# A change to a kernel

A Trainium2 kernel in raw Bass. Each change is traced through the code before it is run; then its result is given, and at the end why.

## The inputs

From the reference program:

~~~python
kernel_name = 'mk_sandwich_d2_jaxref_r8_5d4d50'
~~~

The reference program's inputs, by name, type and shape:

~~~text
L0_attn_x: float32 [1, 2048, 128]
L0_attn_W_in: float32 [128, 1056]
L0_attn_A_log: float32 [32]
L0_attn_dt_bias: float32 [32]
L0_attn_B_norm_bias: float32 [1, 64]
L0_attn_C_norm_bias: float32 [1, 64]
L0_attn_W_out: float32 [256, 128]
L0_ffn_w1_w: float32 [512, 128]
L0_ffn_w1_s: float32 [512]
L0_ffn_w2_w: float32 [512, 128]
L0_ffn_w2_s: float32 [512]
L0_ffn_h1_w: float32 [512, 512]
L0_ffn_h1_s: float32 [512]
L0_ffn_h2_w: float32 [512, 512]
L0_ffn_h2_s: float32 [512]
L0_ffn_w3_w: float32 [128, 512]
L0_ffn_w3_s: float32 [128]
L1_attn_Wq: float32 [128, 64]
L1_attn_Wk: float32 [128, 64]
L1_attn_Wv: float32 [128, 128]
L1_ffn_centroids: float32 [8, 128]
L1_ffn_ln_g: float32 [8, 128]
L1_ffn_ln_b: float32 [8, 128]
L1_ffn_w1: float32 [8, 512, 128]
L1_ffn_b1: float32 [8, 512]
L1_ffn_w2: float32 [8, 128, 512]
L1_ffn_b2: float32 [8, 128]
~~~

## The kernel

This version passes the check below. Parts that the changes do not touch are left out, as marked.

~~~python
from contextlib import ExitStack
import concourse.bass as bass
from concourse import mybir
F32 = mybir.dt.float32
F32R = mybir.dt.float32r
U32 = mybir.dt.uint32
I32 = mybir.dt.int32
ALU = mybir.AluOpType
ACT = mybir.ActivationFunctionType
X = mybir.AxisListType.X
P = 128
T = 2048
D = 128
# ... lines 14 to 20 left out
LEV = 7
SCALE = float(N * R) ** -0.5
F = 512
FB = F // P
G = T // F
TG = F // P
# ... lines 27 to 35 left out
PI = 3.141592653589793
TWO_PI_HI = 6.28125
TWO_PI_LO = 2 * PI - TWO_PI_HI
ROUND = 12582912.0
PI_INSIDE = 3.1415925
DT_MIN, DT_MAX = 1e-4, 0.5
LOWEST = -3e38
def tile(t, c):
    return t[:, bass.ds(c, 1), :].rearrange("p a d -> p (a d)")
def cell(t, c):
    return t[:, bass.ds(c, 1)]
def per_row(t, width):
    return t.unsqueeze(2).to_broadcast([t.shape[0], t.shape[1], width])
def last(c, n=NT):
    return isinstance(c, int) and c == n - 1
def tile_pairs(eng, body, n=NT, first=0):
    for c in range(first):
        body(c, c % 2)
    with eng.Fori(first // 2, n // 2 - 1) as i:
        for k in range(2):
            body(2 * i + k, k)
    for k in range(2):
        body(n - 2 + k, k)
def straight(body, n=NT):
    for c in range(n):
        body(c, c % 2)
class Program:
    def __init__(self, nc, inputs, ctx):
        self.nc, self.i, self.ctx, self.sems, self.counts = nc, inputs, ctx, {}, {}
    def sb(self, stack, name, shape):
        return stack.enter_context(self.nc.sbuf_tensor(name, shape, F32))
    def ps(self, stack, name, shape):
        return stack.enter_context(self.nc.psum_tensor(name, shape, F32))
    def sem(self, name):
        if name not in self.sems:
            self.sems[name] = self.ctx.enter_context(self.nc.semaphore(name))
        return self.sems[name]
    def lead(self, eng, *names, n=LEAD):
        for name in names:
            eng.sem_inc(self.sem(name), n)
    def after(self, eng, name, c):
        eng.wait_ge(self.sem(name), c + 1 + LEAD)
    def settled(self, eng, name, c):
        eng.wait_ge(self.sem(name), c + 1 + LEAD)
    def link(self, eng, ins, name, n=1):
        self.counts[name] = self.counts.get(name, 0) + n
        ins.then_inc(self.sem(name), 1)
        eng.wait_ge(self.sem(name), self.counts[name])
    def load(self, eng, name, dst, src):
        eng.dma_start(dst, src).then_inc(self.sem(name), 16)
    def sum_runs(self, v, name, runs):
        for l in range(len(runs) - 1):
            v.wait_ge(self.sem(name), l + 1)
            pairs = runs[l].rearrange("p (a b) h -> p a b h", b=2)
            self.nc.vector.tensor_tensor(runs[l + 1], pairs[:, :, 0, :], pairs[:, :, 1, :], ALU.add).then_inc(self.sem(name), 1)
    def sum_before(self, t, name, bank, runs):
        for l, run in enumerate(runs):
            t.wait_ge(self.sem(name), l + 1)
            later = bank.rearrange("p (a b n h) -> p a b n h", b=2, n=1 << l, h=run.shape[2])[:, :, 1, :, :]
            before = run.rearrange("p (a b) h -> p a b h", b=2)[:, :, 0:1, :]
            ins = self.nc.tensor.matmul(later, self.ones, before.to_broadcast([P, NT >> (l + 1), 1 << l, run.shape[2]]),
                                        start=False, stop=(l == len(runs) - 1))
        return ins
    def variance(self, v, n, name, stats, moments, eps):
        nc, S, half = self.nc, self.sem, self.half(n)
        for c in self.tiles(n):
            ins = nc.vector.bn_aggr(moments[:, c, :], stats[:, c, :])
        if eps is not None:
            self.link(v, ins, "dve_step")
            ins = nc.vector.tensor_tensor(moments[:, half, 1], moments[:, half, 1], eps[:, half], ALU.add)
        ins.then_inc(S(name + "_var"), 1)
    def root_inverse(self, v, n, name, rstd):
        nc, S, half = self.nc, self.sem, self.half(n)
        v.wait_ge(S(name + "_root"), n + 1)
        nc.vector.reciprocal(rstd[:, half], rstd[:, half]).then_inc(S(name + "_rstd"), 1)
        v.wait_ge(S(name + "_rstd"), n + 1)
    def root_act(self, a, n, name, moments, rstd, eps):
        a.wait_ge(self.sem(name + "_var"), n + 1)
# ... lines 114 to 119 stand in the diff
        return range(NT)[self.half(n)]
    def x_stats(self, v, n):
        self.x_variance(v, n)
        self.x_root_inverse(v, n)
    def x_variance(self, v, n):
        self.variance(v, n, "x", self.st_x, self.mom_x, None)
    def x_root_inverse(self, v, n):
        self.root_inverse(v, n, "x", self.rstd)
    def x_stats_act(self, a, n):
        self.root_act(a, n, "x", self.mom_x, self.rstd, None)
    def layer_stats(self, v, n, eps):
        self.layer_variance(v, n, eps)
        self.layer_factors(v, n)
    def layer_variance(self, v, n, eps):
        self.variance(v, n, "layer", self.st, self.mom, eps)
    def layer_factors(self, v, n):
        half = self.half(n)
        self.root_inverse(v, n, "layer", self.rstd_o)
        self.nc.vector.scalar_tensor_tensor(self.shift_o[:, half], self.mom[:, half, 0], -1.0, self.rstd_o[:, half],
                                            ALU.mult, ALU.mult).then_inc(self.sem("layer_stats"), 1)
    def layer_root(self, a, n, eps):
        self.root_act(a, n, "layer", self.mom, self.rstd_o, eps)
    def layer_scaled(self, a, n, some=slice(None)):
        a.wait_ge(self.sem("layer_stats"), n + 1)
        for c in self.tiles(n)[some]:
            self.nc.scalar.activation(self.ao[:, c, :], self.ao[:, c, :], ACT.Identity, scale=self.rstd_o[:, c:c + 1],
                                      bias=self.shift_o[:, c:c + 1]).then_inc(self.sem("layer_scaled"), 1)
    def layer_added(self, g, n):
        for c in self.tiles(n):
            g.wait_ge(self.sem("layer_scaled"), NT * (n // 2) + c + 1)
            self.nc.gpsimd.tensor_tensor(self.x[:, c, :], self.x[:, c, :], self.ao[:, c, :], ALU.add).then_inc(self.sem("x_added"), 1)
        g.wait_ge(self.sem("x_added"), NT * (n // 2) + c + 1)
    def renew(self, v, n, eps=None):
        self.layer_stats(v, n, eps)
        self.row_stats(v, n)
        self.x_stats(v, n + 2)
    def row_stats(self, v, n):
        for c in self.tiles(n):
            v.wait_ge(self.sem("x_added"), NT * (n // 2) + c + 1)
            ins = self.nc.vector.bn_stats(self.st_x[:, c, :], self.x[:, c, :])
        self.link(v, ins, "dve_step")
    def renew_act(self, a, n, eps=None):
        self.layer_root(a, n, eps)
        self.layer_scaled(a, n)
        self.x_stats_act(a, n + 2)
    def normalise(self, src, dst, c):
        return self.nc.vector.tensor_scalar(dst, tile(src, c), self.mom_x[:, bass.ds(c, 1), 0], cell(self.rstd, c),
                                            ALU.subtract, ALU.mult)
def program(nc, inputs, out):
    with ExitStack() as ctx:
        p = Program(nc, inputs, ctx)
        p.x = p.sb(ctx, "x_res", [P, NT, D])
        p.ao = p.sb(ctx, "layer_out", [P, NT, D])
        p.const = p.sb(ctx, "consts", [P, 6, P])
        p.ident, p.ones, p.shift, p.corner, p.mask_ts, p.mask_st = (p.const[:, j, :] for j in range(6))
        p.st_x = p.sb(ctx, "x_row_stats", [P, NT, 6])
        p.mom_x = p.sb(ctx, "x_moments", [P, NT, 2])
        p.rstd = p.sb(ctx, "x_rstd", [P, NT])
        p.st = p.sb(ctx, "layer_row_stats", [P, NT, 6])
        p.mom = p.sb(ctx, "layer_moments", [P, NT, 2])
        p.rstd_o = p.sb(ctx, "layer_rstd", [P, NT])
        p.shift_o = p.sb(ctx, "layer_shift", [P, NT])
        p.eps_rows = p.sb(ctx, "layer_eps", [P, NT])
# ... lines 183 to 188 stand in the diff
            p.sz = p.sb(m, "silu_z", [P, NT, DI])
            p.bcr = p.sb(m, "bc_rotated", [P, NT, NBC])
            p.es = p.sb(m, "source_scale", [P, LEV + 2, NT, H])
            p.et = p.sb(m, "target_scale", [P, LEV, NT, H])
            p.cd = p.sb(m, "chunk_decay", [N, NT, H])
            p.gmask = p.sb(m, "level_mask", [P, LEV + 1, R, P])
            with ExitStack() as m1:
                p.rest = p.sb(m1, "proj_rest", [P, NT, REST])
                p.tri = p.sb(m1, "triangles", [P, 2 * LEV, P])
                p.vecs = p.sb(m1, "head_vecs", [P, 2, H])
                p.nbias = p.sb(m1, "norm_bias", [P, R + 1, N])
                p.rms = p.sb(m1, "rms", [P, NT, R + 1])
                project(p)
                decays(p)
            scan(p)
        p.wqk = p.sb(ctx, "w_q_k", [P, 2, 2, DQ])
        p.wv = p.sb(ctx, "w_v", [P, D])
        p.cent = p.sb(ctx, "centroids", [P, E])
        mlp(p)
        p.ew1 = p.sb(ctx, "expert_w1", [P, E, F])
        p.ew2 = p.sb(ctx, "expert_w2", [P, E * FB, D])
        p.route = p.sb(ctx, "route_consts", [P, ROUTE[-1][1]])
        p.clear = p.sb(ctx, "clear_slots", [P, SL, D + 1])
        p.slots = nc.dram_tensor("slots", (SL * P, D + 1), F32, kind="Internal").ap()
        p.routed = nc.dram_tensor("routed", (T + SL * P, D), F32, kind="Internal").ap()
        attention(p)
        experts(p, out)
def project(p):
    nc, i = p.nc, p.i
    with ExitStack() as s:
        w_in = p.sb(s, "w_in", [P, DI + R * DI + REST])
        sq = p.sb(s, "squares", [P, 2, NBC])
        pt = p.ps(s, "xt_psum", [P, 2, 512])
        px = p.ps(s, "x_psum", [P, 2, 512])
        pz = p.ps(s, "z_psum", [P, 2, 512])
        pr = p.ps(s, "rest_psum", [P, 2, 512])
        block = s.enter_context(nc.Block())
        @block.sync
        def _(sp):
            for n in range(4):
                p.load(sp, f"x_in{n}", p.x[:, 4 * n:4 * n + 4, :], i["L0_attn_x"][:, 4 * n * P:(4 * n + 4) * P, :].rearrange("a (c p) d -> p (a c) d", p=P))
            p.load(sp, "const_in", p.const[:], i["consts"])
            p.load(sp, "w_in_in", w_in[:], i["L0_attn_W_in"])
            p.load(sp, "tri_in", p.tri[:], i["triangles"])
            p.load(sp, "tri_in", p.gmask[:], i["level_masks"])
            p.load(sp, "vecs_in", p.vecs[:, 0, :], i["L0_attn_dt_bias"].unsqueeze(0).to_broadcast([P, H]))
            p.load(sp, "vecs_in", p.vecs[:, 1, :], i["L0_attn_A_log"].unsqueeze(0).to_broadcast([P, H]))
            for r, name in enumerate(["B", "B", "C"]):
                p.load(sp, "nbias_in", p.nbias[:, r, :], i[f"L0_attn_{name}_norm_bias"].to_broadcast([P, N]))
        @block.vector
        def _(v):
            p.lead(v, "a_xt_out", "a_normed", "squares_summed")
            def stats(n):
                for c in p.tiles(n):
                    v.wait_ge(p.sem(f"x_in{c // 4}"), 16)
                    ins = nc.vector.bn_stats(p.st_x[:, c, :], p.x[:, c, :])
                p.link(v, ins, "dve_step")
                p.x_stats(v, n)
            stats(0)
            def normed(c, k):
                p.after(v, "a_turned", c - 2)
                p.normalise(p.x, p.xn[:, k, :], c).then_inc(p.sem("a_normed"), 1)
            def xt_out(c, k):
                p.after(v, "a_turned", c)
                p.after(v, "projected", c - 2)
                nc.vector.tensor_copy(p.xt[:, k, :], pt[:, k, 0:P]).then_inc(p.sem("a_xt_out"), 1)
            def squares(c, k):
                p.after(v, "squared", c)
                nc.vector.tensor_reduce(tile(p.rms, c), sq[:, k, :].rearrange("p (r n) -> p r n", n=N), X, ALU.add).then_inc(p.sem("squares_summed"), 1)
            normed(0, 0)
            xt_out(0, 0)
            normed(1, 1)
            stats(1)
            def body(c, k):
                if not last(c):
                    xt_out(c + 1, 1 - k)
                if not (isinstance(c, int) and c >= NT - 2):
                    normed(c + 2, k)
# ... lines 267 to 305 left out
        def _(g):
            nc.gpsimd.memset(p.bias[:, 0:1], 1.0)
            nc.gpsimd.memset(p.bias[:, 2:3], LN_EPS)
            nc.gpsimd.memset(p.bias[:, 1:2], RMS_EPS).then_inc(p.sem("bias_set"), 1)
def decays(p):
# ... lines 311 to 315 left out
    S = p.sem
    with ExitStack() as s:
# ... lines 318 to 329 left out
        sums = [(p.et[:, l, :, :], tri[:, l, :]) for l in range(LEV)]
        sums += [(p.es[:, l + 1, :, :], p.shift if l == 0 else tri[:, LEV + l - 1, :]) for l in range(LEV + 1)]
        sums += [(p.cd[:], p.ones[:, 0:N])]
# ... lines 333 to 343 left out
        def _(v):
            step = lambda ins: p.link(v, ins, "dve_step")
# ... lines 346 to 377 left out
            def weighed(first, end):
                for n in range(first, end):
                    v.wait_ge(S("exp_out"), n + 1)
                    step(nc.vector.tensor_tensor(sums[n][0], sums[n][0], w, ALU.mult))
# ... lines 382 to 392 left out
        def _(g):
            step = lambda ins: p.link(g, ins, "pool_step")
# ... lines 395 to 407 left out
        def _(a):
            step = lambda ins: p.link(a, ins, "act_step")
# ... lines 410 to 416 left out
            nc.scalar.activation(dt, u, ACT.Ln, bias=p.bias[:, 0:1]).then_inc(S("softplus_out"), 1)
            nc.scalar.activation(rms[:], rms[:], ACT.Sqrt, scale=1.0 / N, bias=p.bias[:, 1:2]).then_inc(S("rms_root"), 1)
# ... lines 419 to 421 left out
            for n, (dst, _) in enumerate(sums):
# ... lines 423 to 426 left out
        def _(t):
# ... lines 428 to 432 left out
            for n, (dst, lhs) in enumerate(sums):
# ... lines 434 to 444 left out
def scan(p):
    nc = p.nc
    S = p.sem
    with ExitStack() as s:
# ... lines 449 to 483 left out
        def _(a):
# ... lines 485 to 492 left out
            def y_out(c):
# ... lines 494 to 499 left out
                nc.scalar.activation(p.ao[:, c, :], p_y[:, DI:DI + D], ACT.Copy).then_inc(S("c_out"), 1)
# ... lines 501 to 577 left out
        def _(v):
# ... lines 579 to 595 left out
            def out_stats(c):
                p.after(v, "c_out", c)
                nc.vector.bn_stats(tile(p.st, c), tile(p.ao, c)).then_inc(S("c_stats"), 1)
# ... lines 599 to 660 left out
def mixer_eps(p, v, n):
# ... lines 662 to 664 left out
    p.link(v, p.nc.vector.tensor_scalar(ss[:, p.half(n)], ss[:, p.half(n)], LN_EPS / DI, LN_EPS * RMS_EPS,
                                        ALU.mult, ALU.add), "dve_step")
def mlp(p):
    nc, S, i = p.nc, p.sem, p.i
    with ExitStack() as s:
# ... lines 670 to 675 left out
        xn4 = p.sb(s, "mlp_xn", [P, TG, D])
# ... lines 677 to 681 left out
        gelu_out = p.sb(s, "gelu_out", [P, 2, F])
# ... lines 683 to 688 left out
        po = p.ps(s, "mlp_out_psum", [P, TG, D])
# ... lines 690 to 701 left out
                rows = i[name + "T"].rearrange("(k p) o -> p k o", p=P)
                lo = columns[name] - 2 * F
                p.load(sp, f"mlp_w_in{n}", w_late[:, lo:lo + FB * rows.shape[2]].rearrange("p (k o) -> p k o", k=FB), rows)
            late(1, "h1")
            for j, name in enumerate(["w1_s", "w2_s", "h1_s", "h2_s"]):
                p.load(sp, "scales_in", scales[:, j, :], i[name])
            p.load(sp, "scales_in", s3[:], i["L0_ffn_w3_s"].unsqueeze(0).to_broadcast([P, D]))
            late(2, "h2")
            late(2, "w3")
            for j in range(2):
                p.load(sp, "att_in", p.wqk[:, 0, j, :], i["L1_attn_Wq"])
                p.load(sp, "att_in", p.wqk[:, 1, j, :], i["L1_attn_Wk"])
            p.load(sp, "att_in", p.wv[:], i["L1_attn_Wv"])
            p.load(sp, "cent_in", p.cent[:], i["centT"])
        @block.tensor
        def _(t):
            p.lead(t, "d_turned", "d_up", "d_hidden", "d_down")
            def turn(g):
                t.wait_ge(S("d_normed"), g + 1)
                t.wait_ge(S("d_xt_out"), g + LEAD)
                for j in range(TG):
                    ins = nc.tensor.transpose(pt[:, j * P:(j + 1) * P], xn4[:, j, :], p.ident)
                ins.then_inc(S("d_turned"), 1)
            def up(g, blocks):
                t.wait_ge(S("d_xt_out"), g + 1 + LEAD)
                for m in blocks:
                    t.wait_ge(S("d_gated"), hidden(g, m - 2))
                    for bank, name in ((pa, "w1"), (pb, "w2")):
                        lo = columns[name] + m * P
                        for n, (wp, xp) in enumerate(passes):
                            ins = nc.tensor.matmul(bank[:, m % 2, :], w_parts[wp][:, lo:lo + P], xt_parts[xp][:], start=(n == 0), stop=(n == 2))
                    ins.then_inc(S("d_up"), 1)
            def layer(g, l, pieces=None):
                t.wait_ge(S("hidden_weights_low" if l == 0 else "weights_low"), l + 1)
                for m, blocks in pieces or [(m, range(FB)) for m in range(FB)]:
                    for kk in blocks:
                        if kk == 0:
                            t.wait_ge(S("d_gelu"), gelued(g, l, m - 2))
                        if m == 0:
                            t.wait_ge(S("d_gelu_low" if l else "d_gated_low"), hidden(g, kk))
                        lo = columns[f"h{l + 1}"] + kk * F + m * P
                        for n, (wp, hp) in enumerate(passes):
                            ins = nc.tensor.matmul(ph[:, m % 2, :], w_parts[wp][:, lo:lo + P], h[l][hp][:, kk, :],
                                                   start=(kk == 0 and n == 0), stop=(kk == FB - 1 and n == 2))
                    if FB - 1 in blocks:
                        ins.then_inc(S("d_hidden"), 1)
            together = [(0, range(FB - 1)), (1, range(FB - 1)), (0, [FB - 1]), (1, [FB - 1])] + [(m, range(FB)) for m in range(2, FB)]
            def down(g):
                t.wait_ge(S("d_out"), g + LEAD)
                for j in range(TG):
                    for kk in range(FB):
                        if j == 0:
                            t.wait_ge(S("d_gelu"), gelued(g, 1, kk))
                        ins = nc.tensor.matmul(po[:, j, :], h_last[:, kk, j * P:(j + 1) * P], w3[:, kk, :],
                                               start=(kk == 0), stop=(kk == FB - 1))
                ins.then_inc(S("d_down"), 1)
            turn(0)
            t.wait_ge(S("weights_low"), 1)
            up(0, range(FB))
            t.wait_ge(S("mlp_w_in2"), 32)
            def body(g, more=True):
                if more:
                    turn(g + 1)
                layer(g, 0)
                if more:
                    up(g + 1, range(0, FB // 2))
                layer(g, 1, None if more else together)
                if more:
                    up(g + 1, range(FB // 2, FB))
                down(g)
            with t.Fori(0, G - 1) as g:
                body(g)
            body(G - 1, False)
        @block.scalar
        def _(a):
            def weights_high(n):
                lo, hi = cuts[n]
                a.wait_ge(S(f"mlp_w_in{n}"), 16 if n == 1 else 32)
                nc.scalar.activation(w_parts[0][:, lo:hi], uncut[n], ACT.Copy).then_inc(S("weights_high"), 1)
# ... lines 781 to 787 stand in the diff
                    a.wait_ge(S("d_up"), hidden(g, m))
                    a.wait_ge(S("d_gated"), hidden(g, m - 2))
                    nc.scalar.activation(ts[:, m % 2, :], pa[:, m % 2, :], ACT.Tanh, scale=half_s1[:, m:m + 1]).then_inc(S("d_tanh"), 1)
            def gelu(g, l):
                for m in range(FB):
                    a.wait_ge(S("d_hidden"), gelued(g, l, m))
                    if l == 0:
                        a.wait_ge(S("d_gelu_low"), hidden(g, m - 2))
                    elif m == 0:
                        a.wait_ge(S("d_down"), g + LEAD)
                    nc.scalar.activation(h_last[:, m, :] if l else gelu_out[:, m % 2, :], ph[:, m % 2, :], ACT.Gelu, scale=scales[:, 2 + l, m:m + 1]).then_inc(S("d_gelu"), 1)
            a.wait_ge(S("silu_scales"), 1)
            tanh(0, range(FB))
            weights_high(2)
            p.layer_root(a, 1, p.eps_rows)
            p.layer_scaled(a, 1)
            for g in range(G):
                if g == 2:
                    p.layer_root(a, 2, None)
                if g == 3:
                    p.x_stats_act(a, 4)
                gelu(g, 0)
                if g < G - 1:
                    tanh(g + 1, range(0, FB // 2))
                if g == 0:
                    p.x_stats_act(a, 3)
                if g == 2:
                    p.layer_scaled(a, 2)
# ... lines 816 to 821 stand in the diff
                for m in blocks:
                    g.wait_ge(S("d_gated"), hidden(group, m))
                    nc.gpsimd.tensor_tensor(h[0][1][:, m, :], product[:, m % 2, :], h[0][0][:, m, :], ALU.subtract).then_inc(S("d_gated_low"), 1)
                    g.wait_ge(S("d_gated_low"), hidden(group, m))
            def gelu_low(group):
                for m in range(FB):
                    g.wait_ge(S("d_gelu_high"), hidden(group, m))
                    nc.gpsimd.tensor_tensor(h[1][1][:, m, :], gelu_out[:, m % 2, :], h[1][0][:, m, :], ALU.subtract).then_inc(S("d_gelu_low"), 1)
                    g.wait_ge(S("d_gelu_low"), hidden(group, m))
            p.lead(g, "d_gated_low", "d_gelu_low")
            lo, hi = cuts[1]
            g.wait_ge(S("weights_high"), 2)
            nc.gpsimd.tensor_tensor(w_parts[1][:, lo:hi], uncut[1], w_parts[0][:, lo:hi], ALU.subtract).then_inc(S("hidden_weights_low"), 1)
            g.wait_ge(S("hidden_weights_low"), 1)
            gated_low(0, range(FB))
            p.layer_added(g, 1)
            for group in range(G):
                gelu_low(group)
                if group < G - 1:
                    gated_low(group + 1, range(0, FB // 2))
                if group == 2:
                    p.layer_added(g, 2)
                if group < G - 1:
                    gated_low(group + 1, range(FB // 2, FB))
        @block.vector
        def _(v):
            p.lead(v, "d_gated", "d_gelu_high", "d_out", "d_xt_out")
            def normed(g):
                v.wait_ge(S("d_turned"), g + LEAD)
                for j in range(TG):
                    ins = p.normalise(p.x, xn4[:, j, :], TG * g + j)
                ins.then_inc(S("d_normed"), 1)
            def xt_out(g):
                v.wait_ge(S("d_turned"), g + 1 + LEAD)
                v.wait_ge(S("d_up"), hidden(g, -1))
                p.link(v, nc.vector.tensor_copy(xt_parts[0][:], pt[:]), "dve_step")
                nc.vector.tensor_tensor(xt_parts[1][:], pt[:], xt_parts[0][:], ALU.subtract).then_inc(S("d_xt_out"), 1)
            def gated(g, blocks):
                for m in blocks:
                    v.wait_ge(S("d_tanh"), hidden(g, m))
                    p.link(v, nc.vector.scalar_tensor_tensor(ts[:, m % 2, :], ts[:, m % 2, :], 1.0, pa[:, m % 2, :], ALU.add, ALU.mult), "dve_step")
                    v.wait_ge(S("d_gated_low"), hidden(g, m - 2))
                    p.link(v, nc.vector.scalar_tensor_tensor(product[:, m % 2, :], ts[:, m % 2, :], s12[:, m:m + 1], pb[:, m % 2, :],
                                                             ALU.mult, ALU.mult), "dve_step")
                    if g:
                        v.wait_ge(S("d_hidden"), gelued(g - 1, 0, FB - 1))
                    nc.vector.tensor_copy(h[0][0][:, m, :], product[:, m % 2, :]).then_inc(S("d_gated"), 1)
            def weights_low(n):
                lo, hi = cuts[n]
                v.wait_ge(S("weights_high"), n + 1)
                nc.vector.tensor_tensor(w_parts[1][:, lo:hi], uncut[n], w_parts[0][:, lo:hi], ALU.subtract).then_inc(S("weights_low"), 1)
            def gelu_high(g):
                for m in range(FB):
                    v.wait_ge(S("d_gelu"), gelued(g, 0, m))
                    nc.vector.tensor_copy(h[1][0][:, m, :], gelu_out[:, m % 2, :]).then_inc(S("d_gelu_high"), 1)
            def out(g):
                v.wait_ge(S("d_down"), g + 1 + LEAD)
                rows = p.ao[:, TG * g:TG * (g + 1), :]
                nc.vector.tensor_tensor(rows, po[:], s3[:].unsqueeze(1).to_broadcast([P, TG, D]), ALU.mult).then_inc(S("d_out"), 1)
                v.wait_ge(S("d_out"), g + 1 + LEAD)
                for c in range(TG * g, TG * (g + 1)):
                    ins = nc.vector.bn_stats(p.st[:, c, :], p.ao[:, c, :])
                p.link(v, ins, "dve_step")
            normed(0)
            weights_low(0)
            xt_out(0)
            normed(1)
            v.wait_ge(S("scales_in"), 80)
            p.link(v, nc.vector.tensor_scalar(half_s1[:], scales[:, 0, :], 0.5, None, ALU.mult), "dve_step")
            nc.vector.tensor_tensor(s12[:], half_s1[:], scales[:, 1, :], ALU.mult).then_inc(S("silu_scales"), 1)
            gated(0, range(FB))
            mixer_eps(p, v, 1)
            p.layer_stats(v, 1, p.eps_rows)
            weights_low(2)
            for g in range(G):
                if g < G - 1:
                    xt_out(g + 1)
                if g == 2:
# ... lines 900 to 916 left out
def attention(p):
    nc, S, i = p.nc, p.sem, p.i
    with ExitStack() as s:
# ... lines 920 to 926 left out
        val = p.sb(s, "v_rows", [P, NT, D + 1])
# ... lines 928 to 932 left out
        probs = p.sb(s, "probs", [P, 4, F])
        den = p.eps_rows
        with ExitStack() as b:
# ... lines 936 to 947 left out
            def _(g):
                p.layer_added(g, 3)
                nc.gpsimd.memset(cut[:, :, 3:4], 0.0)
                nc.gpsimd.memset(val[:, :, D:D + 1], 1.0)
                p.link(g, nc.gpsimd.memset(p.clear[:, :, 0:D], 0.0), "pool_step")
# ... lines 953 to 987 left out
                    if c == 0:
                        p.layer_root(a, 3, None)
                    if c == 1:
                        p.layer_scaled(a, 3)
                    if c == 4:
                        p.x_stats_act(a, 5)
                straight(body)
            @block.vector
            def _(v):
                p.lead(v, "e_parts", "e_normed")
                def normed(c, k):
                    p.after(v, "e_turned", c - 2)
                    p.normalise(p.x, p.xn[:, k, :], c).then_inc(S("e_normed"), 1)
                normed(0, 0)
                normed(1, 1)
                def body(c, k):
                    if c == 0:
                        p.layer_stats(v, 3, None)
                    if c == 4:
                        p.row_stats(v, 3)
                    if c == 5:
                        p.x_stats(v, 5)
                    if c < NT - 2:
                        normed(c + 2, k)
                    p.after(v, "e_projected", c)
                    nc.vector.tensor_copy(val[:, bass.ds(c, 1), 0:D].rearrange("p a d -> p (a d)"), pv[:, k, 0:D])
                    p.after(v, "e_high", c)
                    nc.vector.tensor_tensor(kl[:, bass.ts(c, P)], pqk[:, k, P:2 * P], kh[:, bass.ts(c, P)], ALU.subtract)
                    nc.vector.tensor_tensor(qs[DQ:P, bass.ts(c, P)], pqk[DQ:P, k, 0:P], qs[DQ:P, bass.ts(c, P)],
                                            ALU.subtract).then_inc(S("e_parts"), 1)
                for c in range(NT):
                    body(c, c % 2)
                nc.vector.memset(part[:], LOWEST)
                for j, source in enumerate((p.ident, p.mask_ts, p.mask_st, p.ones)):
                    nc.vector.tensor_copy(unit[:, j, :], source)
        with ExitStack() as b:
            banks = [p.ps(b, f"score_bank{j}", [P, 512]) for j in range(8)]
            block = b.enter_context(nc.Block())
            chunks = [(c, j) for c in range(NT) for j in range(c // TG + 1)]
            def width(c, j):
                return F if j < c // TG else (c % TG + 1) * P
            @block.tensor
            def _(t):
                for n, (c, j) in enumerate(chunks):
                    if n >= 8:
                        t.wait_ge(S("chunk_read"), n - 7)
                    w = width(c, j)
                    for low, k_part in enumerate((kh, kl)):
                        ins = nc.tensor.matmul(banks[n % 8][:, 0:w], qs[:, c * P:(c + 1) * P], k_part[:, j * F:j * F + w],
                                               start=(low == 0), stop=(low == 1 and j < c // TG))
                    if j == c // TG:
                        ins = nc.tensor.matmul(banks[n % 8][:, w - P:w], ident, mask_ts, start=False, stop=True)
                    ins.then_inc(S("chunk_scored"), 1)
                t.wait_ge(S("max_cut"), 1)
                for g in range(G):
                    for j in range(TG):
                        ins = nc.tensor.transpose(banks[g][0:4, j * P:(j + 1) * P], cut[:, TG * g + j, :], p.ident)
                    ins.then_inc(S("max_turned"), 1)
            @block.vector
            def _(v):
                step = lambda ins: p.link(v, ins, "dve_step")
                for n, (c, j) in enumerate(chunks):
                    v.wait_ge(S("chunk_scored"), n + 1)
                    nc.vector.tensor_reduce(part[:, c, j:j + 1], banks[n % 8][:, 0:width(c, j)], X, ALU.max).then_inc(S("chunk_read"), 1)
                v.wait_ge(S("chunk_read"), len(chunks))
                step(nc.vector.tensor_reduce(mx[:], part[:], X, ALU.max))
                step(nc.vector.tensor_scalar(mx[:], mx[:], -1.0, None, ALU.mult))
                for j in range(2):
                    step(nc.vector.tensor_copy(rounded[:, j, :], mx[:]))
                    nc.vector.tensor_copy(cut[:, :, j], rounded[:, j, :])
                    step(nc.vector.tensor_tensor(mx[:], mx[:], rounded[:, j, :], ALU.subtract))
                nc.vector.tensor_copy(cut[:, :, 2], mx[:]).then_inc(S("max_cut"), 1)
            @block.scalar
            def _(a):
                for g in range(G):
                    a.wait_ge(S("max_turned"), g + 1)
                    nc.scalar.activation(shift[:, g * F:(g + 1) * F], banks[g][0:4, :], ACT.Copy)
        with ExitStack() as b:
# ... lines 1066 to 1071 stand in the diff
                def scores(n):
                    g, kb, t0 = steps[n]
                    if n >= 4:
                        t.wait_ge(S("exp_done"), n - 3)
                    bank, queries, keys = banks[n % 4], slice(g * F + t0 * P, (g + 1) * F), slice(kb * P, (kb + 1) * P)
                    nc.tensor.matmul(bank[:, t0 * P:F], kh[:, keys], qs[:, queries], start=True, stop=False)
                    nc.tensor.matmul(bank[:, t0 * P:F], kl[:, keys], qs[:, queries], start=False, stop=False)
                    ins = nc.tensor.matmul(bank[:, t0 * P:F], ones[0:4, :], shift[:, queries], start=False, stop=(kb < TG * g))
                    if kb >= TG * g:
                        ins = nc.tensor.matmul(bank[:, t0 * P:(t0 + 1) * P], ident, mask_st, start=False, stop=True)
                    ins.then_inc(S("turned_scored"), 1)
                scores(0)
                scores(1)
                for n, (g, kb, t0) in enumerate(steps):
# ... lines 1086 to 1095 stand in the diff
            def _(v):
                for n, (g, kb, t0) in enumerate(steps):
                    if kb == TG * (g + 1) - 1:
# ... lines 1099 to 1107 stand in the diff
                            v.wait_ge(S("v_sums_out"), g + 1)
                            p.link(v, nc.vector.scalar_tensor_tensor(den[:, half], den[:, half], LN_EPS, den[:, half],
                                                                     ALU.mult, ALU.mult), "dve_step")
                    if (g, kb) == (2, 0):
                        p.layer_stats(v, 4, p.eps_rows)
                    if (g, kb) == (2, TG * (g + 1) - 1):
                        p.row_stats(v, 4)
                        p.x_stats(v, 6)
            @block.gpsimd
            def _(g):
                p.layer_added(g, 4)
            @block.scalar
            def _(a):
                for n, (g, kb, t0) in enumerate(steps):
                    a.wait_ge(S("turned_scored"), n + 1)
                    if n >= 4:
                        a.wait_ge(S("v_summed"), n - 3)
                    nc.scalar.activation(probs[:, n % 4, t0 * P:F], banks[n % 4][:, t0 * P:F], ACT.Exp, scale=DQ ** -0.5).then_inc(S("exp_done"), 1)
                    if (g, kb) == (2, 2):
                        p.layer_root(a, 4, p.eps_rows)
# ... lines 1128 to 1133 stand in the diff
    with ExitStack() as s:
        x4 = p.sb(s, "x4", [P, NT, D])
        pay = p.sb(s, "payload", [P, NT, D + 1])
        cent = p.cent
        aff = p.sb(s, "affinity", [P, NT, E])
        gate = p.sb(s, "gate", [P, NT])
        hot = p.sb(s, "one_hot", [P, NT, E])
        pos = p.sb(s, "position", [P, NT, E])
        hot_runs = [hot[:]] + [p.sb(s, f"one_hot_of_{n}", [P, NT // n, E])[:] for n in (2, 4, 8)]
        top = p.sb(s, "top", [P, NT])
        first = p.sb(s, "first_rank", [P, NT])
        ratio = p.sb(s, "xhat_scale", [P, NT])
        share = p.sb(s, "expert_share", [P, E])
        ends = p.sb(s, "expert_ends", [P, 6, E])
        before = p.sb(s, "ends_before", [1, SL, E])
        slot_f = p.sb(s, "slot_float", [P, NT])
        owner_f = p.sb(s, "owner_float", [1, SL])
        slot = s.enter_context(nc.sbuf_tensor("slot", [P, NT], U32))
        owner = s.enter_context(nc.sbuf_tensor("owner", [1, SL], I32))
        vecs = p.sb(s, "expert_vecs", [P, E, D + 2 + FB])
        upto, rank, tiles, numbers, _ = (p.route[:, lo:hi] for lo, hi in ROUTE)
        with ExitStack() as b:
            pt = p.ps(b, "e_xt_psum", [P, 2, 512])
            pa = p.ps(b, "aff_psum", [P, 2, 512])
            pp = p.ps(b, "position_psum", [P, 512])
            pc = p.ps(b, "count_psum", [P, 512])
            block = b.enter_context(nc.Block())
            @block.sync
            def _(sp):
                p.load(sp, "expert_vecs_in", vecs[:, :, 0:D], i["L1_ffn_b2"].unsqueeze(0).to_broadcast([P, E, D]))
                p.load(sp, "expert_vecs_in", vecs[:, :, D:], i["expert_vecs"])
            @block.tensor
            def _(t):
                p.lead(t, "f_turned", "f_multiplied")
                t.wait_ge(S("cent_in"), 16)
                def turn(c, k):
                    p.after(t, "f_normed", c)
                    p.after(t, "f_xt_out", c - 2)
                    nc.tensor.transpose(pt[:, k, 0:P], p.xn[:, k, :], p.ident).then_inc(S("f_turned"), 1)
                turn(0, 0)
                def body(c, k):
                    if not last(c):
                        turn(c + 1, 1 - k)
                    p.after(t, "f_xt_out", c)
                    p.after(t, "f_aff_out", c - 2)
                    nc.tensor.matmul(pa[:, k, 0:E], p.xt[:, k, :], cent[:], start=True, stop=True).then_inc(S("f_multiplied"), 1)
                tile_pairs(t, body)
                t.wait_ge(S("one_hot"), 1)
                t.wait_ge(S("route_in"), 16)
                nc.tensor.matmul(pp[:, 0:NT * E], upto, hot[:].rearrange("p c e -> p (c e)"), start=True, stop=False)
                p.sum_before(t, "one_hot", pp[:, 0:NT * E], hot_runs).then_inc(S("positions_summed"), 1)
                t.wait_ge(S("shared"), 1)
                nc.tensor.matmul(pc[:, 0:E], p.ones, share[:], start=True, stop=True).then_inc(S("counted"), 1)
            @block.scalar
            def _(a):
                p.lead(a, "f_xt_out")
                def body(c, k):
                    p.after(a, "f_turned", c)
                    p.after(a, "f_multiplied", c - 2)
                    nc.scalar.activation(p.xt[:, k, :], pt[:, k, 0:P], ACT.Copy).then_inc(S("f_xt_out"), 1)
                    if c == 0:
                        p.layer_root(a, 5, p.eps_rows)
                    if c == 2:
                        p.layer_scaled(a, 5)
                    if c == 5:
                        p.x_stats_act(a, 7)
                        a.wait_ge(S("xhat_var"), 2)
                        nc.scalar.activation(ratio[:], ratio[:], ACT.Sqrt).then_inc(S("xhat_root"), 1)
                straight(body)
                a.wait_ge(S("aff_bounded"), 1)
                nc.scalar.activation(gate[:], gate[:], ACT.Exp, scale=-1.0).then_inc(S("gate_exp"), 1)
            @block.vector
            def _(v):
                step = lambda ins: p.link(v, ins, "dve_step")
                p.lead(v, "f_normed", "f_kept", "f_aff_out")
                def second_scale(n):
                    half = p.half(n)
                    step(nc.vector.tensor_tensor(ratio[:, half], p.mom_x[:, half, 1], p.rstd[:, half], ALU.mult))
# ... lines 1212 to 1275 left out
            def _(g):
# ... lines 1277 to 1280 left out
                p.link(g, nc.gpsimd.tensor_tensor(pay[:, :, 0:D], x4[:], per_row(ratio[:], D), ALU.mult), "pool_step")
                p.link(g, nc.gpsimd.tensor_copy(pay[:, :, D], numbers), "pool_step")
# ... lines 1283 to 1288 left out
        with ExitStack() as b:
# ... lines 1290 to 1309 left out
            def _(sp):
# ... lines 1311 to 1318 left out
                for n in range(4):
                    rows = slice(n * T // 4, (n + 1) * T // 4)
                    p.load(sp, f"routed_in{n}", p.ao[:, 4 * n:4 * n + 4, :], p.routed[rows, :].rearrange("(c p) d -> p c d", p=P))
# ... lines 1322 to 1360 left out
            def _(a):
                p.lead(a, "s_relu")
                def body(n, q):
# ... lines 1364 to 1366 left out
                    for m in range(FB):
                        ins = nc.scalar.activation(hid[:, k, m * P:(m + 1) * P], ph[:, k, m * P:(m + 1) * P], ACT.Relu,
                                                   bias=own[:, q, D + 2 + m:D + 3 + m])
# ... lines 1370 to 1375 left out
            def _(v):
                step = lambda ins: p.link(v, ins, "dve_step")
# ... lines 1378 to 1412 left out
                for n in range(2):
                    for c in p.tiles(n):
                        v.wait_ge(S(f"routed_in{c // 4}"), 16)
                        nc.vector.scalar_tensor_tensor(p.ao[:, c, :], p.ao[:, c, :], gate[:, c:c + 1], x4[:, c, :],
                                                       ALU.mult, ALU.add).then_inc(S("experts_added"), 1)
                        if c > p.tiles(n)[0]:
                            v.wait_ge(S("experts_added"), c)
                            nc.vector.bn_stats(p.st[:, c - 1, :], p.ao[:, c - 1, :])
                    v.wait_ge(S("experts_added"), c + 1)
                    step(nc.vector.bn_stats(p.st[:, c, :], p.ao[:, c, :]))
                    p.layer_stats(v, 6 + n, None)
                v.wait_ge(S("layer_stats"), 8)
                for c in OUT_BY_DVE:
                    step(nc.vector.tensor_scalar(p.ao[:, c, :], p.ao[:, c, :], p.mom[:, c, 0:1], p.rstd_o[:, c:c + 1],
                                                 ALU.subtract, ALU.mult))
                    nc.vector.tensor_tensor(p.x[:, c, :], p.x[:, c, :], p.ao[:, c, :], ALU.add).then_inc(S("out_added1"), 1)
            @block.gpsimd
            def _(g):
# ... lines 1431 to 1434 left out
                for c in range(NT - len(OUT_BY_DVE)):
                    g.wait_ge(S("layer_scaled"), 3 * NT + c + 1)
                    nc.gpsimd.tensor_tensor(p.x[:, c, :], p.x[:, c, :], p.ao[:, c, :], ALU.add).then_inc(S(f"out_added{2 * c // NT}"), 1)
# ... lines 1438 to 1480 left out
~~~

## The check

Each version is built for the chip and then run in the instruction-level simulator with its race detector on. The run must end, and the outputs must be finite and agree with the reference within bounds. A version can fail by a data race, a semaphore race, a deadlock, NaN or inf, wrong values, a read of memory that it has not written, or a refusal by the build. The simulator fills memory that was never written with NaN and refuses most reads of bytes that still belong to an earlier tile.

## Change 1, to the kernel above

~~~diff
--- before.py
+++ after.py
@@ -114,6 +114,8 @@
         ins = self.nc.scalar.activation(rstd[:, self.half(n)], moments[:, self.half(n), 1], ACT.Sqrt,
                                         bias=0.0 if eps is not None else self.bias[:, 2:3])
         ins.then_inc(self.sem(name + "_root"), 1)
+    def warm(self, a, function):
+        self.nc.scalar.activation(self.warm_cell[:], self.bias[:, 0:1], function)
     def half(self, n):
         return slice(n % 2 * NT // 2, (n % 2 + 1) * NT // 2)
     def tiles(self, n):
@@ -183,6 +185,7 @@
         p.xn = p.sb(ctx, "xn", [P, 2, D])
         p.xt = p.sb(ctx, "xt", [P, 2, P])
         p.bias = p.sb(ctx, "act_bias", [P, 3])
+        p.warm_cell = p.sb(ctx, "warm_cell", [P, 1])
         p.mlp_up = p.sb(ctx, "mlp_up_weights", [P, 2 * F])
         with ExitStack() as m:
             p.xb = p.sb(m, "x_heads", [P, NT, R * DI])
@@ -781,7 +784,7 @@
             p.lead(a, "d_tanh", "d_gelu")
             weights_high(0)
             a.wait_ge(S("bias_set"), 1)
-            nc.scalar.activation(gelu_out[:, 0, 0:1], p.bias[:, 0:1], ACT.Tanh)
+            p.warm(a, ACT.Tanh)
             weights_high(1)
             def tanh(g, blocks):
                 for m in blocks:
@@ -816,6 +819,7 @@
                 gelu(g, 1)
                 if g < G - 1:
                     tanh(g + 1, range(FB // 2, FB))
+            p.warm(a, ACT.Sqrt)
         @block.gpsimd
         def _(g):
             def gated_low(group, blocks):
@@ -1066,6 +1070,8 @@
             banks = [p.ps(b, f"turned_bank{j}", [P, 512]) for j in range(4)]
             sums = [p.ps(b, f"v_sum{j}", [P, 512]) for j in range(TG)]
             block = b.enter_context(nc.Block())
+            def summed(g, j):
+                return sums[j][:, g % 2 * 256:g % 2 * 256 + D + 1]
             steps = [(g, kb, max(0, kb - TG * g)) for g in range(G) for kb in range(TG * (g + 1))]
             @block.tensor
             def _(t):
@@ -1086,10 +1092,10 @@
                     if n + 2 < len(steps):
                         scores(n + 2)
                     t.wait_ge(S("exp_done"), n + 1)
-                    if kb == 0 and g:
-                        t.wait_ge(S("v_sums_out"), g)
+                    if kb == 0 and g >= 2:
+                        t.wait_ge(S("v_sums_out"), g - 1)
                     for j in range(t0, TG):
-                        ins = nc.tensor.matmul(sums[j][:, 0:D + 1], probs[:, n % 4, j * P:(j + 1) * P], val[:, kb, :],
+                        ins = nc.tensor.matmul(summed(g, j), probs[:, n % 4, j * P:(j + 1) * P], val[:, kb, :],
                                                start=(kb == 0), stop=(kb == TG * g + j))
                     ins.then_inc(S("v_summed"), 1)
             @block.vector
@@ -1099,9 +1105,9 @@
                         v.wait_ge(S("v_summed"), n + 1)
                         for j in range(TG):
                             c = TG * g + j
-                            nc.vector.tensor_copy(p.ao[:, c, :], sums[j][:, 0:D])
-                            nc.vector.bn_stats(p.st[:, c, :], sums[j][:, 0:D])
-                            ins = nc.vector.tensor_copy(den[:, c:c + 1], sums[j][:, D:D + 1])
+                            nc.vector.tensor_copy(p.ao[:, c, :], summed(g, j)[:, 0:D])
+                            nc.vector.bn_stats(p.st[:, c, :], summed(g, j)[:, 0:D])
+                            ins = nc.vector.tensor_copy(den[:, c:c + 1], summed(g, j)[:, D:D + 1])
                         ins.then_inc(S("v_sums_out"), 1)
                         if g % 2:
                             half = p.half(4 + g // 2)
@@ -1128,6 +1134,7 @@
                         p.layer_scaled(a, 4)
                     if (g, kb) == (3, 2):
                         p.x_stats_act(a, 6)
+                p.warm(a, ACT.Sqrt)
 def experts(p, out):
     nc, S, i = p.nc, p.sem, p.i
     w1, w2 = p.ew1, p.ew2
~~~

### Trace

1. The diff, hunk by hunk.
- New method `warm`: one ScalarE activation from `self.bias[:, 0:1]` into `self.warm_cell[:]`.
- New SBUF tensor `warm_cell`, `[P, 1]` fp32, held in `ctx`.
- `mlp`, ScalarE: the Tanh preload now writes `warm_cell`, where it wrote `gelu_out[:, 0, 0:1]`.
- `mlp`, ScalarE end: `p.warm(a, ACT.Sqrt)` after the group loop.
- `attention`, last block: helper `summed(g, j)` selects columns `g % 2 * 256` onward, D+1 wide, in `sums[j]`.
- TensorE: the wait on `v_sums_out` goes from `g` (for g ≥ 1) to `g - 1` (for g ≥ 2); the matmul output becomes `summed(g, j)`.
- VectorE: three reads per j go through `summed(g, j)`.
- ScalarE: `p.warm(a, ACT.Sqrt)` after the step loop.

2. Is the input of `warm` written before it is read? `nc.gpsimd.memset(p.bias[:, 0:1], 1.0)` writes it in `project`, and the third memset of that sequence increments `bias_set`. The first `warm` stands after `a.wait_ge(S("bias_set"), 1)`, as the replaced activation did, and reads the same cell. The later two come further down the same ScalarE stream. The value is 1.0, so Tanh and Sqrt both give finite results. The operands are `[P, 1]` fp32 in SBUF, legal for ScalarE.

3. Who else touches `warm_cell`? Three writes, all on ScalarE, and no reader. Before each later write ScalarE has passed waits or a Block end that cover the earlier one, and no value of the cell matters. `gelu_out` loses a dummy write that nobody read: `gelu` writes `gelu_out[:, m % 2, :]` before `d_gelu` releases VectorE. No semaphore is attached to `warm`, so no count moves. The allocation adds one 4-byte column per partition; the total cannot be formed from the printed lines and the growth is small.

4. Does a Sqrt in the ScalarE stream harm its neighbours? After the mlp loop the preceding instruction is tanh or gelu work, and the next block begins its own work. Function tables are loaded by set before the activation that needs them, so this costs time only. The same holds at the end of the exp loop.

5. Geometry of `summed`. D = 128, so D+1 = 129. For even g the columns are 0..128, for odd g 256..384. Each `sums[j]` is `[P, 512]` fp32, 2048 bytes, exactly one bank. Both slices lie inside it and are disjoint. Four `banks` plus four `sums` fill the eight banks, so both halves for a given j share one physical bank.

6. Accumulation bits. `start=(kb == 0)` clears the bits of the whole bank over the written quadrants. Could group 1's start in bank j break group 0's sum? Group 0 ends there with `stop=(kb == TG * g + j)`: for g = 0, j = 3 at kb = 3, step n = 3. Group 1 begins at n = 4, and TensorE's matmuls complete in program order. No group stays open across that start. Only bits are cleared, so group 0's data in columns 0..128 survives. Values are safe in this respect.

7. Reuse of the same half. Group 2 writes columns 0..128 again. `if kb == 0 and g >= 2: t.wait_ge(S("v_sums_out"), g - 1)` waits for 1, the increment after group 0's last copy. Group 3 waits for 2, group 1's copies. The increment sits on the last `den` copy at j = 3, and VectorE is FIFO. The same-column write after read is ordered. `v_sums_out` has a single producer, reaching 1, 2, 3, 4, so its waits are unambiguous.

8. Now adjacent groups, by hand. Steps: g = 0 has n = 0..3; g = 1 has n = 4..11; g = 2 has n = 12..23; g = 3 has n = 24..39. At n = 3 TensorE finishes `sums[3]` and increments `v_summed` to 4. VectorE passes `v.wait_ge(S("v_summed"), n + 1)` with 4 and starts on j = 0: copy to `p.ao`, `bn_stats`, copy to `den`, then j = 1, 2, 3, twelve reads of PSUM in all. TensorE at n = 4 issues `scores(6)`, which needs `exp_done` 3, then needs `exp_done` 5. With g = 1 no wait on `v_sums_out` exists. It then writes `summed(1, 0)` through `summed(1, 3)`, in the very banks VectorE is reading.

9. Does another chain order those? `exp_done` 5 is ScalarE's exp of n = 4, which waits for `turned_scored` 5 and `v_summed` 1. Neither comes from VectorE. `scores(6)` depends on `exp_done` 3 only. The ScalarE roots that depend on VectorE occur at `(g, kb) == (2, 2)` and later, after n = 4. So no path leads from VectorE's reads of group 0 to TensorE's writes of group 1. The old line, `t.wait_ge(S("v_sums_out"), g)` with g = 1, was that path, and it is gone.

10. Do disjoint columns make the access legal? The Trainium skill's page "PSUM — Partial Sum Buffer" says that a TensorE write and a VectorE read on one bank × quadrant collide even on disjoint columns; the hardware does not arbitrate but raises an error and readers may get wrong data. Both accesses here span all 128 partitions, so every quadrant is shared. Column separation does not help.

11. Is overlap realistic? VectorE has twelve instructions to run, while TensorE has one `scores` call before it touches `sums[0]` and then moves on to `sums[3]`. VectorE reaches `sums[3]` last, so the windows plausibly meet. The pattern repeats: group 2 at n = 12 waits only for 1 while VectorE may be reading group 1; group 3 at n = 24 waits only for 2 while group 2's reads run.

12. Remaining reads. `den` and `p.st` still use the same columns c, and `v.wait_ge(S("v_sums_out"), g + 1)` still precedes the eps arithmetic. No deadlock: every wait on `v_sums_out` is weaker than before.

13. Weighing. The warm cell, the has_written bits, same-half reuse and the semaphore counts all close. The fault left is TensorE writing `summed(g + 1, j)` while VectorE reads `summed(g, j)` in the same bank, with nothing ordering them. It is first possible between steps 3 and 4. The forecast is a PSUM bank conflict; the doubt is whether the detector judges by bank or by exact columns.

Verdict before the run: it fails with a data race (chance of passing: 24 in 100).

### Result

The version failed with a data race.

~~~text
PsumBankConflict: PSUM bank conflict (core 0): DVE READ(v_sum0) and the earlier PE WRITE(v_sum0) both use PSUM bank 4, partitions 0-31, and nothing orders them: the earlier instruction is PE instruction #1307 and engine DVE is only synchronized with PE instructions through #1303.
Prior Instruction I-3507 :  PE Matmult wait:S[exp_done]>=5 out=[dt.float32@v_sum0_set+256:[[512, 128], [1, 129]]] in=[dt.float32@v_rows_set:[[2064, 128], [1, 129]], dt.float32@probs_set:[[2048, 128], [1, 128]]] start_tensor_calc=True stop_tensor_calc=False tile_size=(128, 128) tile_position=(0, 0) 
Current Instruction I-3817 : DVE TensorCopy wait:S[v_summed]>=4 out=[dt.float32@layer_out_set:[[2048, 128], [1, 128]]] in=[dt.float32@v_sum0_set:[[512, 128], [1, 128]]] 
~~~

## Trying a fix

Steps 8 to 10 found it. PE #1307 is step 8's first write of group 1, `v_sum0_set+256`, after `exp_done` 5; DVE I-3817 reads `v_sum0` columns 0 to 127 after `v_summed` 4. Both use bank 4. A repair must order each bank's reads before its next group's write.

~~~diff
--- before.py
+++ after.py
@@ -1093,7 +1093,7 @@
                         scores(n + 2)
                     t.wait_ge(S("exp_done"), n + 1)
-                    if kb == 0 and g >= 2:
-                        t.wait_ge(S("v_sums_out"), g - 1)
                     for j in range(t0, TG):
+                        if kb == 0 and g:
+                            t.wait_ge(S("v_sums_out"), TG * (g - 1) + j + 1)
                         ins = nc.tensor.matmul(summed(g, j), probs[:, n % 4, j * P:(j + 1) * P], val[:, kb, :],
                                                start=(kb == 0), stop=(kb == TG * g + j))
@@ -1108,9 +1108,8 @@
                             nc.vector.tensor_copy(p.ao[:, c, :], summed(g, j)[:, 0:D])
                             nc.vector.bn_stats(p.st[:, c, :], summed(g, j)[:, 0:D])
-                            ins = nc.vector.tensor_copy(den[:, c:c + 1], summed(g, j)[:, D:D + 1])
-                        ins.then_inc(S("v_sums_out"), 1)
+                            nc.vector.tensor_copy(den[:, c:c + 1], summed(g, j)[:, D:D + 1]).then_inc(S("v_sums_out"), 1)
                         if g % 2:
                             half = p.half(4 + g // 2)
-                            v.wait_ge(S("v_sums_out"), g + 1)
+                            v.wait_ge(S("v_sums_out"), TG * (g + 1))
                             p.link(v, nc.vector.scalar_tensor_tensor(den[:, half], den[:, half], LN_EPS, den[:, half],
                                                                      ALU.mult, ALU.mult), "dve_step")
~~~

VectorE now counts each bank after its third read, and TensorE waits for that bank's count before the next group's first write there. Overlap between different banks stays. Counts reach 4, 8, 12 and 16, and the `den` arithmetic waits for 8 and 16. The copies need only earlier `v_summed` counts, so no cycle forms. The remaining risk is an unprinted use of `v_sums_out` or a fault hidden behind the first, both unlikely. Chance of passing: 93 in 100.

The patched version passed the check.

The pass confirms that the patched version leaves no bank conflict the check can see; it was not run on a chip. The patch cures the fault: TensorE's first write of a later group in bank j waits for VectorE's reads of that bank, and overlap across different banks stays. Given up is the freedom to start group g + 1 in a bank still unread, so the two column halves of `summed` are no longer needed. The try's sentence that the copies need only earlier `v_summed` counts is too short: VectorE's copies of group 2 stand behind `p.layer_stats(v, 4, p.eps_rows)`, which waits for ScalarE's root at step (2, 2), and those of group 3 stand behind `p.x_stats(v, 6)`, which waits for the root at (3, 2). TensorE issues the scores that those two ScalarE steps need before it waits for the copies of group 2, and it never waits for those of group 3, so there is still no cycle. The warm calls passed with it, untested alone.

## Why change 1 failed

The deciding rule is in the Trainium skill's page "PSUM — Partial Sum Buffer": a TensorE write and a VectorE read must be kept apart by bank × quadrant, whatever the columns. Before the change, `t.wait_ge(S("v_sums_out"), g)` protected every group after the first. A chip would be harmed whenever the accesses overlap: the page reports `PSUM_COLLISION` and wrong read data (not run here).

The trace in hindsight. The forecast was right, and by the true cause. Steps 8 to 10 decided it, and the result settles the doubt of step 13: the detector judges by bank and partitions.

Step 12 is false in "every wait on `v_sums_out` is weaker than before": VectorE's `v.wait_ge(S("v_sums_out"), g + 1)` is unchanged by the change; only TensorE's waits weakened. The absence of a deadlock is not affected. Step 11's repeats at n = 12 and n = 24 follow from the same lines but were not reported. The patched version's waits cover every group after the first, so they close those too.

To carry over. When a change double-buffers accumulators in two column halves of one PSUM bank and relaxes the wait between groups, check that TensorE's write and the other engine's read of that bank × quadrant are still ordered; separate columns do not replace the wait.
